# A change to a kernel

A Trainium2 kernel in raw Bass. Each change is traced through the code before it is run; then its result is given, and at the end why.

## The inputs

From the reference program:

~~~python
kernel_name = 'mk_hybrid_d1_jaxref_r4_7a97df'
~~~

The reference program's inputs, by name, type and shape:

~~~text
L0_attn_a_x: float32 [8, 512, 256]
L0_attn_a_c_attn_w: float32 [768, 256]
L0_attn_a_c_attn_b: float32 [768]
L0_attn_a_q2l_w: float32 [32, 16]
L0_attn_a_q2l_b: float32 [32]
L0_attn_a_kv2l_w: float32 [32, 16]
L0_attn_a_kv2l_b: float32 [32]
L0_attn_a_l2o_w: float32 [16, 32]
L0_attn_a_l2o_b: float32 [16]
L0_attn_a_wqk_w: float32 [32, 32]
L0_attn_a_wqk_b: float32 [32]
L0_attn_a_cproj_w: float32 [256, 256]
L0_attn_a_cproj_b: float32 [256]
L0_attn_b_gamma: float32 [256]
L0_attn_b_beta: float32 [256]
L0_attn_b_in_w: float32 [256, 1024]
L0_attn_b_conv_w: float32 [512, 4]
L0_attn_b_conv_b: float32 [512]
L0_attn_b_xproj_w: float32 [512, 96]
L0_attn_b_dt_w: float32 [64, 512]
L0_attn_b_dt_b: float32 [512]
L0_attn_b_A_log: float32 [512, 16]
L0_attn_b_D_skip: float32 [512]
L0_attn_b_conv_w_b: float32 [512, 4]
L0_attn_b_conv_b_b: float32 [512]
L0_attn_b_xproj_w_b: float32 [512, 96]
L0_attn_b_dt_w_b: float32 [64, 512]
L0_attn_b_dt_b_b: float32 [512]
L0_attn_b_A_log_b: float32 [512, 16]
L0_attn_b_D_skip_b: float32 [512]
L0_attn_b_merge_w: float32 [1024, 512]
L0_attn_b_out_w: float32 [512, 256]
L0_ffn_w_gate: float32 [704, 256]
L0_ffn_w_up: float32 [704, 256]
L0_ffn_w_down: float32 [256, 704]
~~~

## The kernel

This version passes the check below. Parts that the changes do not touch are left out, as marked.

~~~python
from contextlib import ExitStack
from itertools import chain
import numpy as np
import concourse.bass as bass
from concourse import mybir
from concourse.alu_op_type import AluOpType as ALU
ACT = mybir.ActivationFunctionType
AX = mybir.AxisListType
F32 = mybir.dt.float32
BF16 = mybir.dt.bfloat16
I32 = mybir.dt.int32
P = 128
B, T, C = 8, 512, 256
TT = T // P
CK = C // P
H, HD, L = 16, 16, 32
HPC = P // HD
# ... lines 18 to 20 left out
FT = (F + P - 1) // P
FR = F - (FT - 1) * P
FH = F // 2
BLK = 16
DI, DS, DC, DR = 512, 16, 4, 64
DT = DI // P
PAD = DC - 1
XD = DR + 2 * DS
EPS = 1e-5
NP, NQ = 2 * DT, DS // 2
# ... lines 31 to 45 stand in the diff
    def __init__(self, sem, known):
        self.sem, self.known = sem, known
        self.n = 0
        self.names = {}
    def mark(self, *name):
        self.n += 1
        if name:
            self.names[name] = self.n
        return 1
    def at(self, *name):
        return self.known.get(name, 1)
# ... lines 57 to 60 left out
    order, at, ready_t, ready_p = [], {}, {}, {}
# ... lines 62 to 124 left out
    for _ in range(visits):
        next(side)
def drain(side):
    for _ in side:
        pass
def hybrid_block(nc, known, d, out):
    with ExitStack() as ctx:
        def sb(name, shape, dt=F32):
            return ctx.enter_context(nc.sbuf_tensor("sb_" + name, shape, dt))
        def sem(name):
            return ctx.enter_context(nc.semaphore(name))
        def scratch(name, shape):
            return nc.dram_tensor(name, shape, F32, kind="Internal").ap()
        ident = sb("ident", [P, P])
        identb = sb("identb", [P, P], BF16)
        maskb = sb("maskb", [P, P], BF16)
        cos, sin = sb("cos", [P, T]), sb("sin", [P, T])
# ... lines 142 to 147 stand in the diff
        b_qk = sb("b_qk", [P, 1])
        w_v = sb("w_v", [P, CK, C])
        biases = sb("biases", [L + 1, C])
        b_v, b_proj = biases[0:1], biases[L:L + 1]
        w_proj = sb("w_proj", [P, MT, C])
        w_gu = sb("w_gu", [P, CK, 2 * F])
        w_down = sb("w_down", [P, FT, C])
# ... lines 155 to 160 left out
        neg_a = sb("neg_a", [P, 2, DT, DS])
# ... lines 162 to 180 left out
        def area(*shape, start=None, rows=P):
            if start is not None:
                place[0] = start
            n = int(np.prod(shape))
            a = place[0]
            place[0] += n
            assert place[0] <= ARENA, place[0]
            v = arena[0:rows, a:a + n]
            if len(shape) == 2:
                v = v.rearrange("p (a b) -> p a b", b=shape[1])
            if len(shape) == 3:
                v = v.rearrange("p (a b c) -> p a b c", b=shape[1], c=shape[2])
            return v
# ... lines 194 to 201 stand in the diff
        W = place[0]
        lat = [area(MT, T, start=W), area(MT, T)]
        val = area(TT * C + HD)
        at_cs = place[0]
        cs, sn = area(2, T), area(2, T)
        pr, prT = area(2, T, start=at_cs), area(3, T)
        yT, einv_wide = area(T, start=at_xT), area(T)
# ... lines 209 to 217 left out
        zs = area(DT, T)
        zraw += [zs]
        yg = arena[:, W:W + DT * T].rearrange("p (a b) -> p a b", b=T)
        qn_w, qm_w = [area(F, start=0), area(F)], [area(F), area(F)]
        wat = area(3 * CK, C)
        rows_gu = area(2 * F * CK)
        rows_d = area(CK * F)
# ... lines 225 to 239 stand in the diff
        s_kept_x, s_kept_zs = sem("residual_stored"), sem("gate_stored")
        s_kept_xc = [sem("xc_stored_0"), sem("xc_stored_1")]
        s_kept_z = [sem("dt_input_stored_0"), sem("dt_input_stored_1")]
# ... lines 243 to 250 stand in the diff
        G = Steps(sem("gpsimd_steps"), known.get("G", {}))
        def col(ap, n):
            return ap.rearrange("(a p) -> p a", p=n)
        fold_loads = [
            (wat, d["c_attn_w"].rearrange("(s p) c -> p s c", p=P)),
            (ident[:, :], d["c_ident"]), (e16[:, :], d["c_e16"]),
            (ones[0:1, :], d["c_ones"]), (ones[L:L + 1, :], d["c_ones"]),
# ... lines 258 to 291 left out
        for s, e in enumerate(("", "_b")):
            loads += [
                (w_conv[:, s], d["conv_w" + e].rearrange("(a p) k -> p a k", p=P)),
                (b_conv[:, s], col(d["conv_b" + e], P)),
# ... lines 296 to 302 stand in the diff
        def by_block(ap):
            return ap.rearrange("p (a e) -> p a e", e=BLK)
        def by_scale(scales, n):
            return scales[:, 0:n // BLK].unsqueeze(2).to_broadcast([P, n // BLK, BLK])
        def weight_rows(i):
            return rows_gu[:, i * F:i * F + F] if i < 2 * CK else rows_d[:, (i - 2 * CK) * F:(i - 2 * CK) * F + F]
        def pair(tiles, which):
# ... lines 310 to 313 left out
            return (3 + 4 * w + 2 * h + k) % 8
        def unit(K):
# ... lines 316 to 323 stand in the diff
            return 9 + 6 * t
        def lat_banks(j):
            return (SB[0], SB[1]) if j in (0, 2, 4, 5, 6) else (SB[2], SB[3])
        LAT_AT = (4, 6, 8, 10, 12, 15, 18, 20)
        def prep_bank(m):
            return SB[(2 + m) % 4]
# ... lines 330 to 336 left out
        def _(sp):
# ... lines 338 to 345 left out
            def merge(c, n):
                latest = min((c + 2 if n is None else n) - 1, B - 1)
                for v in range(MERGE_N):
                    if v == 0 and c != B - 1:
                        if latest >= 0:
# ... lines 351 to 353 left out
                            for s in range(2):
                                sp.wait_ge(s_kept_xc[s], done)
                                sp.wait_ge(s_kept_z[s], done)
                                sp.wait_ge(s_rows[s], done)
# ... lines 358 to 365 left out
            def last_loads():
                store_out(B - 2)
                sp.wait_ge(s_out, 16 * (B - 1))
                sp.dma_start(yg, kept_zs[B - 1]).then_inc(s_yg, 16)
                sp.dma_start(x[:, :, :], kept_x[B - 1]).then_inc(s_x, 16)
# ... lines 371 to 378 left out
            def prep(n):
                for v in range(PREP_N):
# ... lines 381 to 391 left out
                    for s, at_xc, at_rows, at_z in ((0, 16, 18, 23), (1, 20, 23, 26)):
# ... lines 393 to 395 left out
                        if v == at_rows:
                            sp.wait_ge(A.sem, A.at("xds", n, s))
                            sp.dma_start(rows_bc[n, s], xds[s][DR:XD]).then_inc(s_rows[s], 16)
# ... lines 399 to 416 left out
            def load_xc(g):
                b, p = divmod(g, NP)
                s, m = divmod(p, DT)
                if g >= 2:
# ... lines 421 to 454 stand in the diff
                for k in range(NU):
# ... lines 456 to 469 stand in the diff
            drain(beside(B - 1, None))
            store_out(B - 1)
            sp.wait_ge(s_out, 16 * B)
        @block.vector
        def _(v):
            def after(n):
                v.wait_ge(V.sem, n)
            def amax(src, dst, *name):
                v.tensor_reduce(dst, by_block(src), AX.X, ALU.max, apply_absolute_value=True).then_inc(V.sem, V.mark())
            def scales(amax_, s):
                after(V.n)
                v.tensor_scalar(s, amax_, 1.0 / 6.0, 1e-12, ALU.mult, ALU.max).then_inc(V.sem, V.mark())
# ... lines 482 to 492 left out
            def magic(qm_):
                after(V.n)
                v.tensor_scalar(qm_, qm_, 1.0, MAGIC, ALU.max, ALU.mult).then_inc(V.sem, V.mark())
            def add_magic(qn_, qm_):
                after(V.n)
                v.tensor_tensor(qn_, qn_, qm_, ALU.add).then_inc(V.sem, V.mark())
# ... lines 499 to 503 left out
            def moments(w):
                after(V.n)
                v.tensor_tensor(moment[:, w, 0], stats[:, w, :, 1], stats[:, w, :, 4], ALU.add).then_inc(V.sem, V.mark())
                v.tensor_tensor(moment[:, w, 1], stats[:, w, :, 1], stats[:, w, :, 4], ALU.subtract
                                ).then_inc(V.sem, V.mark())
                v.tensor_tensor(moment[:, w, 2], stats[:, w, :, 2], stats[:, w, :, 5], ALU.add).then_inc(V.sem, V.mark())
                after(V.n)
                v.tensor_scalar(less_mean[:, w], moment[:, w, 0], -0.5, None, ALU.mult).then_inc(V.sem, V.mark())
                v.scalar_tensor_tensor(moment[:, w, 3], moment[:, w, 1], 0.25, moment[:, w, 1], ALU.mult, ALU.mult
                                       ).then_inc(V.sem, V.mark())
            def variance(w, *name):
# ... lines 515 to 518 left out
                v.tensor_scalar(ve[:, w], var[:, w], EPS, None, ALU.add).then_inc(V.sem, V.mark("var", *name))
# ... lines 520 to 550 left out
            def ffn(b, f):
                for i in range(FFN_N):
# ... lines 553 to 569 left out
                    for t in range(TT):
                        d = i - tile_at(t)
                        if d == 5:
                            v.wait_ge(E.sem, E.at("up", b, f, t))
                            v.wait_ge(A.sem, A.at("silu", b, f, t))
                            v.tensor_tensor(hh.rearrange("p (a b) -> p a b", b=FH),
                                            sg.rearrange("p (a b) -> p a b", b=FH),
                                            psum[:, SB[2]:SB[3] + 1, 0:FH], ALU.mult).then_inc(V.sem, V.mark("h", b, f, t))
# ... lines 578 to 615 left out
            def attention(n):
                for i in range(ATT_N):
                    if 0 <= i - 1 < NS:
                        kind, t, o, ne = STEPS[i - 1]
                        bank = SB[(i - 1) % 3]
                        if kind == "S":
                            kl, at = (t + 1) * P, t * H + o
                            v.wait_ge(E.sem, E.at("score", n, i - 1))
                            v.tensor_reduce(nmax[:, at:at + ne],
                                            psum[:, bank, 0:ne * kl].rearrange("p (e k) -> p e k", k=kl),
                                            AX.X, ALU.max, negate=True).then_inc(V.sem, V.mark("peak", n, i - 1))
                        if kind == "T":
                            v.wait_ge(E.sem, E.at("einvT", n, t))
                            v.wait_ge(A.sem, A.at("yT", n, t))
                            v.tensor_tensor(yT, yT, psum[:, bank], ALU.mult).then_inc(V.sem, V.mark("divided", n, t))
# ... lines 631 to 646 left out
            def prep(n):
                for i in range(PREP_N):
# ... lines 649 to 651 left out
                    if i == 2:
                        v.wait_ge(G.sem, G.at("rstd", n, "prep"))
                        v.tensor_tensor(ve3[:, :], rstd[:, 1], rstd[:, 1], ALU.mult).then_inc(V.sem, V.mark())
                        after(V.n)
                        v.tensor_tensor(ve3[:, :], ve3[:, :], var[:, 1], ALU.mult).then_inc(V.sem, V.mark())
                        after(V.n)
                        v.tensor_scalar(ve3[:, :], ve3[:, :], EPS, None, ALU.add).then_inc(V.sem, V.mark("var3", n))
# ... lines 659 to 680 left out
                    yield from prep(n)
# ... lines 682 to 688 stand in the diff
                                       ALU.mult, ALU.add).then_inc(V.sem, V.mark("ycat", g))
# ... lines 690 to 695 stand in the diff
            v.memset(zerob[:, :], 0.0).then_inc(V.sem, V.mark())
# ... lines 697 to 699 left out
            v.tensor_scalar(qk17[:, :, L:2 * L:2], qk17[:, :, 1:L:2], -1.0, None, ALU.mult).then_inc(V.sem, V.mark())
            v.tensor_copy(qk17[:, :, L + 1:2 * L:2], qk17[:, :, 0:L:2]).then_inc(V.sem, V.mark("qk17"))
            v.tensor_copy(rep16.rearrange("p (h j) -> p h j", j=HD),
                          ident[0:HD, 0:HD].unsqueeze(1).to_broadcast([HD, HPC, HD])).then_inc(V.sem, V.mark("rep16"))
            v.tensor_reduce(heads_of, ident[:, :].rearrange("p (h j) -> p h j", j=HD), AX.X, ALU.max
# ... lines 705 to 711 stand in the diff
                                heads_of.unsqueeze(2).to_broadcast([P, HPC, 2 * L]), ALU.mult
                                ).then_inc(V.sem, V.mark("bd", w))
            v.wait_ge(E.sem, E.at("rep_v"))
            v.tensor_tensor(bdv, psum[:, 2, 0:HD].unsqueeze(1).to_broadcast([P, HPC, HD]),
                            heads_of.unsqueeze(2).to_broadcast([P, HPC, HD]), ALU.mult).then_inc(V.sem, V.mark("bdv"))
# ... lines 717 to 720 left out
            for i in range(3 * CK):
# ... lines 722 to 730 left out
                grid(qn_w[i % 2], qm_w[i % 2], "w", i)
# ... lines 732 to 740 stand in the diff
                side = beside(b - 1 if b >= 1 else None, b + 1 if b + 1 < B else None)
# ... lines 742 to 748 stand in the diff
                            factors, products = factors[:, ::-1], products[:, ::-1]
                        if e == 0:
                            v.wait_ge(G.sem, G.at("dBu", K))
                        v.wait_ge(A.sem, A.at("dA", K, e))
                        v.tensor_tensor_scan(products if e == 1 and shared(K) else factors, factors, products, 0.0,
# ... lines 754 to 763 stand in the diff
                    advance(side, visits[2 * k + 1])
            make_ycat(NG - 1)
            drain(beside(B - 1, None))
        @block.gpsimd
        def _(g):
# ... lines 769 to 781 left out
            def ffn(b, f):
                for i in range(FFN_N):
# ... lines 784 to 786 left out
                    for w, first in ((0, 6), (1, 10)):
                        if i == first:
                            g.wait_ge(V.sem, V.at("grid", b, f, "x", w))
                            nc.gpsimd.tensor_tensor(by_block(pair(xq, w)), by_block(qnx[w]), by_scale(qx_s[:, w], 2 * C),
                                                    ALU.mult).then_inc(G.sem, G.mark("xq", b, f, w))
# ... lines 792 to 799 left out
            def latents(n):
                for i in range(LAT_N):
# ... lines 802 to 807 left out
                    if i == 5:
                        nc.gpsimd.memset(val[:, TT * C:TT * C + HD], 0.0).then_inc(G.sem, G.mark("val_end", n))
# ... lines 810 to 815 left out
            def spread_heads(n, t, a):
                nc.gpsimd.tensor_tensor(qz[:, :, 2 * a:2 * a + 2],
                                        lat[0][:, :, t * P:t * P + P].unsqueeze(2).to_broadcast([P, MT, 2, P]),
                                        own_rows[:, 2 * a:2 * a + 2].unsqueeze(1).unsqueeze(3).to_broadcast([P, MT, 2, P]),
                                        ALU.mult).then_inc(G.sem, G.mark("qz", n, t, a))
# ... lines 821 to 850 left out
            def soft_sums(p):
                g.wait_ge(A.sem, A.at("soft_back", p))
                nc.gpsimd.tensor_tensor(soft[:, 1], soft[:, 1], soft[:, 3], ALU.add).then_inc(G.sem, G.mark("soft_sum", p))
# ... lines 854 to 888 stand in the diff
                g.wait_ge(V.sem, V.at("grid", "w", i))
                nc.gpsimd.tensor_tensor(by_block(weight_rows(i)), by_block(qn_w[i % 2]), by_scale(q_s, F), ALU.mult
# ... lines 891 to 893 left out
            soft_sums(0)
            make_dt(0)
# ... lines 896 to 898 left out
            for b in range(B):
                visits = pace(b)
                side = beside(b - 1 if b >= 1 else None, b + 1 if b + 1 < B else None)
                for k in range(NU):
                    K = b * NU + k
                    p, q = divmod(K, NQ)
                    if K + 2 < NK:
                        make_dBu(K + 2)
# ... lines 907 to 920 stand in the diff
        @block.scalar
        def _(a):
            def copy(dst, src, *name):
                nc.scalar.activation(dst, src, ACT.Copy).then_inc(A.sem, A.mark(*name))
            def normalize(w, src, dst, t, *name):
                nc.scalar.activation(dst[:, t], src[:, t], ACT.Identity, bias=shift[:, w, t:t + 1],
                                     scale=rstd[:, w, t:t + 1]).then_inc(A.sem, A.mark(*name))
# ... lines 928 to 956 left out
            def latents(n):
                for i in range(LAT_N):
# ... lines 959 to 965 left out
                    for first, m in ((15, 0), (15, 1), (18, 2), (18, 3)):
                        if i == first:
                            a.wait_ge(E.sem, E.at("qf_ps", n, m))
                            nc.scalar.activation(lat[0][:, m], psum[:, SB[2 + m % 2]], ACT.Identity, bias=b_qk[:, 0:1],
                                                 scale=SCALE).then_inc(A.sem, A.mark("qf", n, m))
# ... lines 971 to 1011 left out
            def prep(n):
                def tap(s, m):
                    nc.scalar.activation(xc[s][:, m], psum[:, prep_bank(m)], ACT.Identity, bias=b_conv[:, s, m:m + 1],
                                         scale=w_conv[:, s, m, PAD:DC]).then_inc(A.sem, A.mark("tap", n, s, m))
# ... lines 1016 to 1019 left out
                for i in range(PREP_N):
# ... lines 1021 to 1030 left out
                    if i in (6, 7):
                        k = i - 6
                        a.wait_ge(E.sem, E.at("hT_ps", n, k))
                        nc.scalar.activation(xT[:, k], psum[:, SB[k]], ACT.Identity, bias=beta[:, k:k + 1],
                                             scale=gamma[:, k:k + 1]).then_inc(A.sem, A.mark("hT", n, k))
# ... lines 1036 to 1074 left out
            nc.scalar.activation(b_qk[:, :], b_qk[:, :], ACT.Copy, scale=SCALE).then_inc(A.sem, A.mark())
# ... lines 1076 to 1089 left out
            a.wait_ge(E.sem, E.at("b_v"))
            copy(b_v, psum[0:1, 6, 0:C], "w_v")
# ... lines 1092 to 1099 stand in the diff
                    a.wait_ge(E.sem, E.at("w_gu", k, c))
                    copy(w_gu[:, k, c * T:c * T + n], psum[:, c, 0:n], "w_gu", k, c)
# ... lines 1102 to 1106 left out
            def soft_in(p):
                b, i = divmod(p, NP)
                s, m = divmod(i, DT)
# ... lines 1110 to 1116 stand in the diff
                                     ).then_inc(A.sem, A.mark("soft_abs", p))
                nc.scalar.activation(soft[:, 1], z_in, ACT.Relu, bias=b_dt[:, s, m:m + 1]
                                     ).then_inc(A.sem, A.mark("soft_relu", p))
            def soft_exp(p):
                a.wait_ge(A.sem, A.at("soft_abs", p))
                nc.scalar.activation(soft[:, 0], soft[:, 0], ACT.Exp, scale=-1.0).then_inc(A.sem, A.mark("soft_exp", p))
                a.wait_ge(A.sem, A.at("soft_exp", p))
                nc.scalar.activation(soft[:, 2], soft[:, 0], ACT.Identity, bias=1.0).then_inc(A.sem, A.mark("soft_one", p))
            def soft_ln(p):
                a.wait_ge(A.sem, A.at("soft_one", p))
                nc.scalar.activation(soft[:, 3], soft[:, 2], ACT.Ln).then_inc(A.sem, A.mark("soft_ln", p))
                a.wait_ge(A.sem, A.at("soft_ln", p))
                nc.scalar.activation(soft[:, 2], soft[:, 2], ACT.Identity, bias=minus_one[:, :]
# ... lines 1130 to 1143 stand in the diff
            factors(0, 0)
            factors(0, 1)
            for b in range(B):
                visits = pace(b)
                side = beside(b - 1 if b >= 1 else None, b + 1 if b + 1 < B else None)
                for k in range(NU):
                    K = b * NU + k
                    p, q = divmod(K, NQ)
                    advance(side, visits[2 * k])
                    if K + 1 < NK:
                        factors(K + 1, 0)
                        factors(K + 1, 1)
# ... lines 1156 to 1164 stand in the diff
        @block.tensor
        def _(pe):
            def accumulate(dst, pairs, *name):
                for i, (lhs, rhs) in enumerate(pairs):
                    mm = pe.matmul(dst, lhs, rhs, start=(i == 0), stop=(i == len(pairs) - 1))
                if name:
                    mm.then_inc(E.sem, E.mark(*name))
            def turn(dst, src, *name):
                mm = pe.transpose(dst, src, ident[0:src.shape[0], 0:src.shape[0]])
                if name:
                    mm.then_inc(E.sem, E.mark(*name))
            summing = [False]
# ... lines 1177 to 1180 left out
            def merge_tiles(c, first, end):
                for k in range(first, end):
                    pe.wait_ge(V.sem, V.at("ycat", c * NP + k))
                    if k == 0:
                        pe.wait_ge(V.sem, V.at("ffn_out", c - 1, 1, TT - 1))
                    for j in range(DT):
                        mm = pe.matmul(psum[:, SB[j]], w_merge[:, k, j * P:j * P + P], ycat[:, k],
                                       start=(k == 0), stop=(k == NP - 1))
                        if k == NP - 1:
                            mm.then_inc(E.sem, E.mark("merged", c, j))
            def merge(c, n):
                for v in range(MERGE_N):
                    if c == B - 1 and v == 0:
                        merge_tiles(c, NP - 1, NP)
                    if c is not None:
                        for i in range(3 * v, min(3 * v + 3, 2 * DT * DT)) if c != B - 1 else ():
                            j, k = divmod(i, 2 * DT)
                            if i == 0:
                                pe.wait_ge(V.sem, V.at("ycat", c * NP + NP - 2))
                                pe.wait_ge(A.sem, A.at("zraw", c + 1, 1, DT - 1))
                            if i == 2 * DT - 1:
                                pe.wait_ge(V.sem, V.at("ycat", c * NP + NP - 1))
                            mm = pe.matmul(psum[:, SB[j]], w_merge[:, k, j * P:j * P + P], ycat[:, k],
                                           start=(k == 0), stop=(k == 2 * DT - 1))
                            if k == 2 * DT - 1:
                                mm.then_inc(E.sem, E.mark("merged", c, j))
# ... lines 1207 to 1213 left out
            def ffn(b, f):
                for i in range(FFN_N):
# ... lines 1216 to 1226 left out
                    for t in range(TT):
# ... lines 1228 to 1254 left out
                        if d == 16:
                            pe.wait_ge(A.sem, A.at("hqT_sb", b, f, t, 1))
                            rows = [P] * (FT - 1) + [FR]
# ... lines 1258 to 1302 left out
            def attention(n):
                for i in range(ATT_N):
# ... lines 1305 to 1314 left out
                    if 0 <= i - 5 < NS and STEPS[i - 5][0] == "S" and mixed_with(i - 5) == i - 5:
# ... lines 1316 to 1323 left out
                        for k in range(t + 1):
                            for head, slot, e in mine:
                                r, m = HEADS[head]
                                at, c = k * C + HD * (4 * m + r), e * (t + 1) + k
                                mm = pe.matmul(psum[L * r:L * r + L, SB[4], m * P:m * P + P], val[:, at:at + L],
                                               prT[:, slot, c * P:c * P + P], start=(k == 0), stop=(k == t))
                        mm.then_inc(E.sem, E.mark("mix", n, j))
                    if i < NS:
                        kind, t, o, ne = STEPS[i]
                        bank = SB[i % 3]
                        last = before(i, "STP", 3)
                        if kind != "N" and last >= 0:
                            was, t_was = STEPS[last][0:2]
                            if was == "S":
                                pe.wait_ge(A.sem, A.at("exp", n, last))
# ... lines 1339 to 1404 left out
            def beside(c, n):
# ... lines 1406 to 1408 left out
                if n is not None:
                    yield from latents(n)
                    yield from attention(n)
                    yield from ffn(n, 0)
# ... lines 1413 to 1432 stand in the diff
            for w in range(2):
                accumulate(psum[:, 1 + 6 * w, 0:2 * L], [(rep16, qk17[0:HD, w])], "rep", w)
            pe.wait_ge(V.sem, V.at("mt17"))
            accumulate(psum[:, 2, 0:HD], [(rep16, mt17[0:HD])], "rep_v")
# ... lines 1437 to 1450 left out
            for w in range(2):
                for r in range(2):
                    for q in range(4):
                        c = (2 * w + r) * MT
                        accumulate(psum[L * q:L * q + L, 5, c:c + MT],
                                   [(qk17[:, w, r * L:r * L + L], bq17[:, w * H + q:w * H + H:4])],
                                   *(("b_lat",) if w == 1 and r == 1 and q == 3 else ()))
            pe.wait_ge(A.sem, A.at("w_lat", 0, 1, 1))
            for h in range(H):
                accumulate(psum[0:1, 6, h * HD:h * HD + HD], [(bq17[:, 2 * H + h:2 * H + h + 1], mt17)],
                           *(("b_v",) if h == H - 1 else ()))
            pe.wait_ge(A.sem, A.at("w_v"))
# ... lines 1463 to 1468 stand in the diff
                    c = i // 4
                    if k >= 1 and i % 4 == 0:
                        pe.wait_ge(A.sem, A.at("w_gu", k - 1, c))
                    turn(psum[:, c, (i % 4) * P:(i % 4) * P + P], rows_gu[:, i * C + k * P:i * C + k * P + P],
# ... lines 1473 to 1484 left out
            for b in range(B):
                visits = pace(b)
# ... lines 1487 to 1500 stand in the diff
    bf16 = mybir.dt.np(BF16)
    rates = 1.0 / 10000.0 ** (np.arange(0, L, 2, dtype=np.float32) / np.float32(L))
    angle = np.outer(np.arange(T, dtype=np.float32), rates.astype(np.float32)).astype(np.float32)
    tile4 = lambda a: np.ascontiguousarray(np.tile(np.repeat(a, 2, axis=-1).T, (P // L, 1)).astype(np.float32))
    sel = np.zeros((3, 2 * DS, 2 * DS, P), np.float32)
    for r in range(2 * DS):
# ... lines 1507 to 1527 left out
    for _ in range(2):
# ... lines 1529 to 1535 left out
~~~

## The check

Each version is built for the chip and then run in the instruction-level simulator with its race detector on. The run must end, and the outputs must be finite and agree with the reference within bounds. A version can fail by a data race, a semaphore race, a deadlock, NaN or inf, wrong values, a read of memory that it has not written, or a refusal by the build. The simulator fills memory that was never written with NaN and refuses most reads of bytes that still belong to an earlier tile.

## Change 1, to the kernel above

~~~diff
--- before.py
+++ after.py
@@ -31,15 +31,17 @@
 NU = NP * NQ
 NK = B * NU
 NG = B * NP
-SLOTS, BS, CS = 4, 2, 3
-ADDED, SHARED = range(21, 43), tuple(range(15, NU, 2))
+SLOTS, US, RS = 4, 2, 3
+CT = P // DS
+QG = P // L
+ND = 2 * B
+SHARED = tuple(range(15, NU, 2))
 YB = 2
 SB = (3, 4, 5, 6, 7)
 SCALE = float(L) ** -0.5
 NEG = -1e30
 MAGIC = 1.5 * 2.0 ** 22
 EXPONENT = 0x7F800000
-LEAST, MOST = -1e-22, 1e25
 TIE = 1.0 - 2.0 ** -22
 EXP_SET = "natural_log_exp_and_others"
 class Steps:
@@ -142,6 +144,7 @@
         ones = sb("ones", [L + 1, P])
         zerob = sb("zerob", [P, P], BF16)
         e16 = sb("e16", [1, 17])
+        w_sum = sb("w_sum", [P, QG * (L + CT)])
         w_lat = [[sb(f"w_lat{w}{r}", [P, CK, HL]) for r in range(2)] for w in range(2)]
         b_lat = sb("b_lat", [P, 2 * 2 * MT])
         w_qk = sb("w_qk", [P, P])
@@ -194,8 +197,10 @@
         ycat = area(2 * DT, T, start=0)
         soft = area(4, T)
         zt = soft[:, 3]
-        dt, u, xcr = area(2, T), area(2, T), area(2, T)
-        rows_b, rows_c = [area(2, T) for _ in range(BS)], [area(2, T) for _ in range(CS)]
+        dt, u = soft[:, 0], soft[:, 1]
+        xcr = area(2, T)
+        rows_u, rows_dt = [area(2, T) for _ in range(US)], [area(2, T) for _ in range(RS)]
+        bt, ct = area(2, T), area(2, T)
         dBu = [area(2, T) for _ in range(SLOTS)]
         at_xT = place[0]
         xT, xh, xq = area(CK, T), area(TT, C), area(TT, C)
@@ -225,15 +230,16 @@
         qk17, bq17 = area(2, 2 * L, rows=17), area(3 * H, rows=17)
         kv2l_a, l2oT, mt17 = area(17, rows=L), area(HD, rows=L), area(HD, rows=17)
         lob = area(HD, rows=1)
-        rep16, heads_of = area(P, rows=HD), area(HPC)
+        rep16, heads_of, channel_of = area(P, rows=HD), area(HPC), area(CT)
         bd, bdv = [area(HPC, 2 * L), area(HPC, 2 * L)], area(HPC, HD)
-        a_log = area(2, DT * DS)
+        a_log, a_log_nc = area(P), area(P)
         psum = ctx.enter_context(nc.psum_tensor("banks", [P, 8, T], F32))
         rows_bc = scratch("rows_bc", (B, 2, 2 * DS, T))
         kept_x = scratch("kept_x", (B, P, TT, C))
         kept_zs = scratch("kept_zs", (B, P, DT, T))
         kept_xc = scratch("kept_xc", (B, 2, P, DT, T))
         kept_z = scratch("kept_z", (B, 2, P, DT, T))
+        kept_dt, kept_u = scratch("kept_dt", (NG, P, T)), scratch("kept_u", (NG, P, T))
         s_fold, s_mid, s_w = sem("fold_weights_loaded"), sem("front_weights_loaded"), sem("weights_loaded")
         s_xin, s_out = sem("x_loaded"), sem("out_stored")
         s_rows = [sem("b_c_rows_stored_0"), sem("b_c_rows_stored_1")]
@@ -243,8 +249,11 @@
         s_x, s_yg = sem("residual_loaded"), sem("gate_loaded")
         s_zt = sem("dt_input_loaded")
         s_xcr = [sem("xc_loaded_0"), sem("xc_loaded_1")]
-        s_b = [sem(f"b_spread_{i}") for i in range(BS)]
-        s_c = [sem(f"c_spread_{i}") for i in range(CS)]
+        s_kept_dt, s_kept_u = sem("dt_stored"), sem("u_stored")
+        s_u = [sem(f"u_spread_{i}") for i in range(US)]
+        s_dt = [sem(f"dt_spread_{i}") for i in range(RS)]
+        s_bt = [sem(f"b_states_{i}") for i in range(2)]
+        s_ct = [sem(f"c_states_{i}") for i in range(2)]
         V = Steps(sem("vector_steps"), known.get("V", {}))
         A = Steps(sem("scalar_steps"), known.get("A", {}))
         E = Steps(sem("tensor_steps"), known.get("E", {}))
@@ -296,7 +305,7 @@
                 (w_x[:, s], d["xproj_w" + e].rearrange("(a p) n -> p a n", p=P)),
                 (w_dt[:, s], d["dt_w" + e]),
                 (b_dt[:, s], col(d["dt_b" + e], P)),
-                (a_log[:, s].rearrange("p (a n) -> p a n", n=DS), d["A_log" + e].rearrange("(a p) n -> p a n", p=P)),
+                (a_log[DT * DS * s:DT * DS * s + DT * DS], d["A_log" + e].rearrange("(a c) n -> a (c n)", c=CT)),
                 (d_skip[:, s], col(d["D_skip" + e], P)),
             ]
         FOLD, MID, LOADED = 16 * len(fold_loads), 16 * len(mid_loads), 16 * len(loads)
@@ -316,8 +325,12 @@
             b, k = divmod(K, NU)
             p, q = divmod(k, NQ)
             return b, p, q, p // DT, p % DT
-        def added(K):
-            return K < NK - NU and K % NU in ADDED
+        def row_block(q, e):
+            return QG * ((2 * q + e) % QG) + q // 2
+        def last_of(gd):
+            return (gd + 1) * DT * NQ - 1
+        def summed(K):
+            return E.at("summed", K // 2)
         def shared(K):
             return K >= NK - NU and K % NU in SHARED
         def tile_at(t):
@@ -421,34 +434,54 @@
                     sp.wait_ge(V.sem, V.at("ycat", g - 2))
                 sp.wait_ge(s_kept_xc[s], 16 * (b + 1))
                 sp.dma_start(xcr[:, g % 2], kept_xc[b, s, :, m]).then_inc(s_xcr[g % 2], 16)
-            def spread_b(K):
-                b, p, q, s, m = unit(K)
-                if m == 0 and q == 0:
-                    sp.wait_ge(s_rows[s], 16 * (b + 1))
-                if K >= BS:
-                    sp.wait_ge(G.sem, G.at("dBu", K - BS))
-                rows = rows_bc[b, s, 2 * q:2 * q + 2]
-                sp.dma_start(rows_b[K % BS], rows.unsqueeze(0).to_broadcast([P, 2, T])).then_inc(s_b[K % BS], 16)
-            def spread_c(K):
-                b, p, q, s, m = unit(K)
-                if m == 0 and q == 0:
-                    sp.wait_ge(s_rows[s], 16 * (b + 1))
-                if K >= CS and shared(K - CS):
-                    sp.wait_ge(V.sem, V.at("hc", K - CS, 0))
-                    sp.wait_ge(G.sem, G.at("hc", K - CS))
-                elif K >= CS:
-                    sp.wait_ge(V.sem, V.at("hc", K - CS, 1))
-                rows = rows_bc[b, s, DS + 2 * q:DS + 2 * q + 2]
-                sp.dma_start(rows_c[K % CS], rows.unsqueeze(0).to_broadcast([P, 2, T])).then_inc(s_c[K % CS], 16)
+            def store_dt(g):
+                sp.wait_ge(G.sem, G.at("dt", g))
+                sp.dma_start(kept_dt[g], dt).then_inc(s_kept_dt, 16)
+            def store_u(g):
+                sp.wait_ge(G.sem, G.at("u", g))
+                sp.dma_start(kept_u[g], u).then_inc(s_kept_u, 16)
+            def over_states(kept, q, e):
+                r = CT * row_block(q, e)
+                return kept[r:r + CT].unsqueeze(0).to_broadcast([DS, CT, T])
+            def spread_u(K):
+                g, q = divmod(K, NQ)
+                if q == 0:
+                    sp.wait_ge(s_kept_u, 16 * (g + 1))
+                if K >= US:
+                    sp.wait_ge(G.sem, G.at("dBu", K - US))
+                for e in range(2):
+                    sp.dma_start(rows_u[K % US][:, e], over_states(kept_u[g], q, e)).then_inc(s_u[K % US], 16)
+            def spread_dt(K):
+                g, q = divmod(K, NQ)
+                if q == 0:
+                    sp.wait_ge(s_kept_dt, 16 * (g + 1))
+                if K >= RS:
+                    sp.wait_ge(A.sem, A.at("dA", K - RS, 1))
+                for e in range(2):
+                    sp.dma_start(rows_dt[K % RS][:, e], over_states(kept_dt[g], q, e)).then_inc(s_dt[K % RS], 16)
+            def load_states(gd):
+                b, s = divmod(gd, 2)
+                sp.wait_ge(s_rows[s], 16 * (b + 1))
+                if gd >= 2:
+                    sp.wait_ge(G.sem, G.at("dBu", last_of(gd - 2)))
+                sp.dma_start(bt[:, gd % 2], rows_bc[b, s, 0:DS].unsqueeze(1).to_broadcast([DS, CT, T])
+                             ).then_inc(s_bt[gd % 2], 16)
+                if gd >= 2:
+                    sp.wait_ge(V.sem, V.at("hc", last_of(gd - 2), 1))
+                sp.dma_start(ct[:, gd % 2], rows_bc[b, s, DS:2 * DS].unsqueeze(1).to_broadcast([DS, CT, T])
+                             ).then_inc(s_ct[gd % 2], 16)
             drain(beside(None, 0))
             load_xc(0)
-            for K in range(BS):
-                spread_b(K)
-            for K in range(CS):
-                spread_c(K)
-            for K in range(BS, BS + 2):
-                spread_b(K)
+            load_states(0)
+            store_dt(0)
+            for K in range(RS):
+                spread_dt(K)
+            store_u(0)
+            for K in range(US):
+                spread_u(K)
             load_z(1)
+            for K in range(US, US + 2):
+                spread_u(K)
             for b in range(B):
                 visits = pace(b)
                 side = beside(b - 1 if b >= 1 else None, b + 1 if b + 1 < B else None)
@@ -456,14 +489,19 @@
                     K = b * NU + k
                     g, q = divmod(K, NQ)
                     advance(side, visits[2 * k])
-                    if K + BS + 2 < NK:
-                        spread_b(K + BS + 2)
-                    if K + CS < NK:
-                        spread_c(K + CS)
+                    if K + US + 2 < NK:
+                        spread_u(K + US + 2)
+                    if K + RS < NK:
+                        spread_dt(K + RS)
                     if q == 0 and g + 1 < NG:
                         load_xc(g + 1)
+                    if g + 1 < NG and q == 3:
+                        store_dt(g + 1)
+                        store_u(g + 1)
                     if q == NQ - 2 and g + 2 < NG:
                         load_z(g + 2)
+                    if K % (DT * NQ) == DT * NQ - 4 and K + 4 < NK:
+                        load_states((K + 4) // (DT * NQ))
                     if K == NK - NU + EARLY_MERGE[0]:
                         last_loads()
                     advance(side, visits[2 * k + 1])
@@ -682,7 +720,7 @@
             def make_ycat(g):
                 b, p = divmod(g, NP)
                 s, m = divmod(p, DT)
-                v.wait_ge(E.sem, E.at("summed", g * NQ + NQ - 1))
+                v.wait_ge(E.sem, summed(g * NQ + NQ - 1))
                 if p == 0 and b >= 1:
                     v.wait_ge(E.sem, E.at("merged", b - 1, DT - 1))
                 v.scalar_tensor_tensor(ycat[:, p], xcr[:, g % 2], d_skip[:, s, m:m + 1], psum[:, YB],
@@ -690,6 +728,7 @@
             v.memset(w_qk[:, :], 0.0).then_inc(V.sem, V.mark())
             v.memset(w_proj[:, :, :], 0.0).then_inc(V.sem, V.mark())
             v.memset(own_rows[:, :], 0.0).then_inc(V.sem, V.mark())
+            v.memset(w_sum[:, :], 0.0).then_inc(V.sem, V.mark())
             after(V.n)
             for r in range(4):
                 v.memset(own_rows[L * r:L * r + L, r:r + 1], 1.0).then_inc(V.sem, V.mark())
@@ -705,7 +744,11 @@
                             ).then_inc(V.sem, V.mark("heads_of"))
             v.wait_ge(E.sem, E.at("mt17"))
             v.tensor_copy(mt17, psum[0:17, 0, 0:HD]).then_inc(V.sem, V.mark("mt17"))
-            v.wait_ge(V.sem, V.at("heads_of"))
+            v.tensor_reduce(channel_of, ident[:, :].rearrange("p (n c) -> p c n", c=CT), AX.X, ALU.max
+                            ).then_inc(V.sem, V.mark("channel_of"))
+            v.wait_ge(V.sem, V.at("channel_of"))
+            v.tensor_copy(w_sum[:, :].rearrange("p (o x) -> p o x", x=L + CT)[:, :, 0:CT],
+                          channel_of.unsqueeze(1).to_broadcast([P, QG, CT])).then_inc(V.sem, V.mark("w_sum"))
             for w in range(2):
                 v.wait_ge(E.sem, E.at("rep", w))
                 v.tensor_tensor(bd[w], psum[:, 1 + 6 * w, 0:2 * L].unsqueeze(1).to_broadcast([P, HPC, 2 * L]),
@@ -732,9 +775,10 @@
                 advance(front, 4)
             advance(front, LAT_N + ATT_N - 1 - 4 * 3 * CK)
             v.wait_ge(s_w, LOADED)
+            v.tensor_copy(a_log_nc.rearrange("p (n c) -> p n c", c=CT), a_log.rearrange("p (c n) -> p n c", n=DS)
+                          ).then_inc(V.sem, V.mark("a_log"))
             v.wait_ge(A.sem, A.at("rates"))
-            v.tensor_scalar(neg_a[:, :, :, :], neg_a[:, :, :, :], -1.0, LEAST, ALU.mult, ALU.min
-                            ).then_inc(V.sem, V.mark("neg_a"))
+            v.tensor_scalar(neg_a[:, :, :, :], neg_a[:, :, :, :], -1.0, None, ALU.mult).then_inc(V.sem, V.mark("neg_a"))
             drain(front)
             for b in range(B):
                 visits = pace(b)
@@ -742,7 +786,8 @@
                 for k in range(NU):
                     K = b * NU + k
                     g, q = divmod(K, NQ)
-                    back = g % NP >= DT
+                    gd = g // DT
+                    back = gd % 2 == 1
                     for e in range(2):
                         factors, products = psum[:, e], dBu[K % SLOTS][:, e]
                         if back:
@@ -754,10 +799,10 @@
                                              ALU.mult, ALU.add).then_inc(V.sem, V.mark("scan", K, e))
                     advance(side, visits[2 * k])
                     for e in range(1 if shared(K) else 2):
-                        if e == 0:
-                            v.wait_ge(s_c[K % CS], 16 * (K // CS + 1))
+                        if e == 0 and K % (DT * NQ) == 0:
+                            v.wait_ge(s_ct[gd % 2], 16 * (gd // 2 + 1))
                         v.wait_ge(V.sem, V.at("scan", K, e))
-                        v.tensor_tensor(dBu[K % SLOTS][:, e], psum[:, e], rows_c[K % CS][:, e], ALU.mult
+                        v.tensor_tensor(dBu[K % SLOTS][:, e], psum[:, e], ct[:, gd % 2], ALU.mult
                                         ).then_inc(V.sem, V.mark("hc", K, e))
                     if q == 0 and g >= 1:
                         make_ycat(g - 1)
@@ -854,35 +899,27 @@
                 nc.gpsimd.tensor_tensor(soft[:, 0], soft[:, 0], soft[:, 2], ALU.subtract
                                         ).then_inc(G.sem, G.mark("soft_rest", p))
             def make_dt(p):
-                if p >= 2:
-                    g.wait_ge(A.sem, A.at("dA", (p - 2) * NQ + NQ - 1, 1))
                 g.wait_ge(G.sem, G.at("soft_rest", p))
-                nc.gpsimd.tensor_tensor(dt[:, p % 2], soft[:, 0], soft[:, 1], ALU.add).then_inc(G.sem, G.mark("dt", p))
+                nc.gpsimd.tensor_tensor(dt, soft[:, 0], soft[:, 1], ALU.add).then_inc(G.sem, G.mark("dt", p))
             def make_u(p):
-                edge = 0 if p % NP < DT else T - 1
                 g.wait_ge(G.sem, G.at("dt", p))
                 g.wait_ge(s_xcr[p % 2], 16 * (p // 2 + 1))
-                nc.gpsimd.tensor_tensor(u[:, p % 2], dt[:, p % 2], xcr[:, p % 2], ALU.mult).then_inc(G.sem, G.mark("u", p))
-                g.wait_ge(G.sem, G.at("u", p))
-                nc.gpsimd.memset(dt[:, p % 2, edge:edge + 1], MOST).then_inc(G.sem, G.mark("edge", p))
+                nc.gpsimd.tensor_tensor(u, dt, xcr[:, p % 2], ALU.mult).then_inc(G.sem, G.mark("u", p))
             def make_dBu(K):
-                p = K // NQ
-                g.wait_ge(s_b[K % BS], 16 * (K // BS + 1))
+                gd = K // (DT * NQ)
+                g.wait_ge(s_u[K % US], 32 * (K // US + 1))
                 if K >= SLOTS:
-                    g.wait_ge(E.sem, E.at("summed", K - SLOTS))
-                if K % NQ == 0:
-                    g.wait_ge(G.sem, G.at("u", p))
-                nc.gpsimd.tensor_tensor(dBu[K % SLOTS], u[:, p % 2].unsqueeze(1).to_broadcast([P, 2, T]), rows_b[K % BS],
+                    g.wait_ge(E.sem, summed(K - SLOTS))
+                if K % (DT * NQ) == 0:
+                    g.wait_ge(s_bt[gd % 2], 16 * (gd // 2 + 1))
+                nc.gpsimd.tensor_tensor(dBu[K % SLOTS], rows_u[K % US], bt[:, gd % 2].unsqueeze(1).to_broadcast([P, 2, T]),
                                         ALU.mult).then_inc(G.sem, G.mark("dBu", K))
             def weigh_state(K):
+                gd = K // (DT * NQ)
                 g.wait_ge(V.sem, V.at("scan", K, 1))
-                g.wait_ge(s_c[K % CS], 16 * (K // CS + 1))
-                nc.gpsimd.tensor_tensor(dBu[K % SLOTS][:, 1], dBu[K % SLOTS][:, 1], rows_c[K % CS][:, 1], ALU.mult
+                g.wait_ge(s_ct[gd % 2], 16 * (gd // 2 + 1))
+                nc.gpsimd.tensor_tensor(dBu[K % SLOTS][:, 1], dBu[K % SLOTS][:, 1], ct[:, gd % 2], ALU.mult
                                         ).then_inc(G.sem, G.mark("hc", K))
-            def add_states(K):
-                g.wait_ge(V.sem, V.at("hc", K, 1))
-                nc.gpsimd.tensor_tensor(dBu[K % SLOTS][:, 0], dBu[K % SLOTS][:, 0], dBu[K % SLOTS][:, 1], ALU.add
-                                        ).then_inc(G.sem, G.mark("pair", K))
             front = beside(None, 0)
             advance(front, MERGE_N + 1)
             for i in range(3 * CK):
@@ -907,14 +944,11 @@
                     if shared(K):
                         weigh_state(K)
                     advance(side, visits[2 * k])
-                    if added(K):
-                        add_states(K)
                     if p + 1 < NG:
+                        if q == 2:
+                            soft_sums(p + 1)
+                            make_dt(p + 1)
                         if q == 3:
-                            soft_sums(p + 1)
-                        if q == 4:
-                            make_dt(p + 1)
-                        if q == 5:
                             make_u(p + 1)
                     advance(side, visits[2 * k + 1])
             drain(beside(B - 1, None))
@@ -1092,8 +1126,9 @@
             front = beside(None, 0)
             advance(front, MERGE_N + LAT_N + ATT_N)
             a.wait_ge(s_w, LOADED)
-            nc.scalar.activation(neg_a[:, :, :, :].rearrange("p s a n -> p (s a n)"),
-                                 a_log.rearrange("p s n -> p (s n)"), ACT.Exp).then_inc(A.sem, A.mark("rates"))
+            a.wait_ge(E.sem, E.at("a_log"))
+            nc.scalar.activation(neg_a[:, :, :, :].rearrange("p s a n -> p (s a n)"), psum[:, 2, T - P:T], ACT.Exp
+                                 ).then_inc(A.sem, A.mark("rates"))
             for k in range(CK):
                 for c in range(3):
                     n = min(T, 2 * F - c * T)
@@ -1110,7 +1145,8 @@
                 z_in = zt if p >= 1 else zraw[0][:, 0]
                 if p >= 1:
                     a.wait_ge(s_zt, 16 * p)
-                    a.wait_ge(G.sem, G.at("dt", p - 1))
+                    a.wait_ge(s_kept_dt, 16 * p)
+                    a.wait_ge(s_kept_u, 16 * p)
                 else:
                     a.wait_ge(A.sem, A.at("zraw", 0, 0, 0))
                 nc.scalar.activation(soft[:, 0], z_in, ACT.Abs, bias=b_dt[:, s, m:m + 1]
@@ -1130,14 +1166,15 @@
                                      ).then_inc(A.sem, A.mark("soft_back", p))
             def factors(K, e):
                 b, p, q, s, m = unit(K)
-                if q == 0 and e == 0:
-                    a.wait_ge(G.sem, G.at("edge", K // NQ))
+                j = row_block(q, e)
+                if e == 0:
+                    a.wait_ge(s_dt[K % RS], 32 * (K // RS + 1))
                 if K >= 1 and e == 1 and shared(K - 1):
                     a.wait_ge(V.sem, V.at("scan", K - 1, e))
                 elif K >= 1:
                     a.wait_ge(V.sem, V.at("hc", K - 1, e))
-                nc.scalar.activation(psum[:, e], dt[:, (K // NQ) % 2], ACT.Exp,
-                                     scale=neg_a[:, s, m, 2 * q + e:2 * q + e + 1]).then_inc(A.sem, A.mark("dA", K, e))
+                nc.scalar.activation(psum[:, e], rows_dt[K % RS][:, e], ACT.Exp, scale=neg_a[:, s, m, j:j + 1]
+                                     ).then_inc(A.sem, A.mark("dA", K, e))
             soft_in(0)
             soft_exp(0)
             soft_ln(0)
@@ -1156,9 +1193,8 @@
                     if p + 1 < NG:
                         if q == 0:
                             soft_in(p + 1)
+                            soft_exp(p + 1)
                         if q == 1:
-                            soft_exp(p + 1)
-                        if q == 2:
                             soft_ln(p + 1)
                     advance(side, visits[2 * k + 1])
             drain(beside(B - 1, None))
@@ -1413,20 +1449,20 @@
                     yield from prep(n)
             def state_sum(K):
                 g, q = divmod(K, NQ)
-                if q == 0 and g >= 1:
+                o = q // 2
+                if o == 0 and g >= 1:
                     pe.wait_ge(V.sem, V.at("ycat", g - 1))
-                if added(K):
-                    pe.wait_ge(G.sem, G.at("pair", K))
-                last = 0 if added(K) else 1
-                for e in range(last + 1):
-                    if e == 1 and shared(K):
-                        pe.wait_ge(G.sem, G.at("hc", K))
-                    elif not added(K):
-                        pe.wait_ge(V.sem, V.at("hc", K, e))
-                    mm = pe.matmul(psum[:, YB], ident[:, :], dBu[K % SLOTS][:, e],
-                                   start=(q == 0 and e == 0), stop=(q == NQ - 1 and e == last))
-                mm.then_inc(E.sem, E.mark("summed", K))
-                summing[0] = q < NQ - 1
+                for k in (K, K + 1):
+                    if shared(k):
+                        pe.wait_ge(G.sem, G.at("hc", k))
+                pe.wait_ge(V.sem, V.at("hc", K + 1, 0 if shared(K + 1) else 1))
+                for k in (K, K + 1):
+                    for e in range(2):
+                        r = L * ((2 * k + e) % QG)
+                        mm = pe.matmul(psum[r:r + L, YB], w_sum[:, L * o:L * o + L], dBu[k % SLOTS][:, e],
+                                       start=(o == 0), stop=(o == QG - 1))
+                mm.then_inc(E.sem, E.mark("summed", K // 2))
+                summing[0] = o < QG - 1
             pe.wait_ge(s_fold, FOLD)
             accumulate(psum[0:17, 0, 0:HD], [(kv2l_a, l2oT), (e16[:, :], lob)], "mt17")
             pe.wait_ge(V.sem, V.at("rep16"))
@@ -1463,6 +1499,8 @@
             pe.wait_ge(s_mid, MID)
             front = beside(None, 0)
             advance(front, MERGE_N + LAT_N + ATT_N)
+            pe.wait_ge(V.sem, V.at("a_log"))
+            turn(psum[:, 2, T - P:T], a_log_nc, "a_log")
             pe.wait_ge(G.sem, G.at("wq", 2 * CK - 1))
             for k in range(CK):
                 for i in range(2 * F // P):
@@ -1487,14 +1525,14 @@
                 side = beside(b - 1 if b >= 1 else None, b + 1 if b + 1 < B else None)
                 for k in range(NU):
                     K = b * NU + k
-                    if K >= 1:
-                        state_sum(K - 1)
+                    if K >= 2 and K % 2 == 0:
+                        state_sum(K - 2)
                     advance(side, visits[2 * k])
                     advance(side, visits[2 * k + 1])
                     if b == B - 1 and k in EARLY_MERGE:
                         i = EARLY_MERGE.index(k)
                         merge_tiles(b, i + 2 if i else 0, i + 3)
-            state_sum(NK - 1)
+            state_sum(NK - 2)
             drain(beside(B - 1, None))
         return {"V": V.table(), "A": A.table(), "E": E.table(), "G": G.table()}
 def constants():
~~~

### Trace

1. Hunks in order.
- Constants: US=2, RS=3, CT=8, QG=4; ADDED, LEAST, MOST removed.
- New SBUF w_sum [128,160].
- Arena: dt, u alias soft[:,0], soft[:,1]; rows_u, rows_dt, bt, ct replace rows_b, rows_c; channel_of, a_log_nc added.
- DRAM kept_dt, kept_u; semaphores s_kept_dt, s_kept_u, s_u, s_dt, s_bt, s_ct.
- a_log load: 64 rows per direction.
- Helpers row_block, last_of, summed.
- SP: store_dt/u, spread_u/dt, load_states; prologue and loop.
- VectorE: make_ycat wait, w_sum build, a_log copy, neg_a, ct read.
- GpSimd: make_dt, make_u, make_dBu, weigh_state; edge memset and add_states removed.
- ScalarE: rates from psum[:, 2, 384:512]; soft_in waits; factors; soft schedule.
- TensorE: state_sum over pairs into bank 2 quadrants; a_log transpose into bank 2; loop calls.

2. Arena size. Old: ycat 4096 + soft 2048 + 3072 + 2048 + 3072 + dBu 4096 = 18432 elements. New: 4096 + 2048 + xcr 1024 + rows_u 2048 + rows_dt 3072 + bt, ct 2048 + 4096 = 18432. at_xT is unchanged. w_sum adds 640 bytes per partition; the SBUF total cannot be formed.

3. Layout. Partition p = 8n + c. `over_states` broadcasts to [DS, CT, T] with state outer, and bt, ct broadcast state rows over c. `channel_of` is 1 where p % 8 == c. Its blocks sit at w_sum columns 0, 40, 80, 120. The windows `L*o:L*o+L` start at 0, 32, 64, 96, so the offsets are 8o. The output row is 32·((2q+e)%4) + 8·(q//2) + c, which equals 8·row_block + c. For q=5, e=1: row_block = 12+2 = 14, rows 112–119; r = 96, o = 2, rows 112–119. They agree.

4. Rates. A_log [512,16] becomes 64 rows of (c n), row = 16m + j. The copy reorders to (n c), and the transpose gives partition 8n + c, column 64s + 16m + j, which is `neg_a[:, s, m, j]`. The scan starts from 0.0, so the first factor multiplies zero and the removed edge memset and LEAST clamp are not needed.

5. Accumulation in bank 2. Pair o=0 issues four `start` matmuls at r = 0, 32, 64, 96. The Trainium skill, PSUM — Partial Sum Buffer, states that groups in different quadrants of one bank are independent. Each quadrant gets one start and three additions. The wait on `("ycat", g - 1)` at o == 0 protects the previous read. w_sum is zeroed, `after(V.n)` follows, and its mark precedes every hc mark that TensorE waits on.

6. Aliased dt and u. `make_dt` waits soft_rest and `make_u` waits dt before it overwrites soft[:,1]. `soft_in(p)` waits `s_kept_dt` and `s_kept_u` at 16p, so stores 0..p−1 have read those bytes before ScalarE rewrites them. Store p depends on soft_in(p), so one DMA at most is in flight on each semaphore. The removed wait on G dt(p−1) is implied by the store's own wait.

7. Ring semaphores. s_u[0]: K=0 waits 32, K=2 waits 64, K=510 waits 8192. spread_u(K) is held by dBu(K−2), which itself waited for the full count. s_dt: K=3 waits 64 on slot 0, and its DMAs are held by dA(0,1). Can `V.at("hc", last_of(gd-2), 1)` name a missing mark and fall back to 1? The largest gd is 15, last_of(13) = 447 < NK−NU = 448, so that unit is never shared and the mark exists.

8. Cycles. GpSimd trip K=2 runs make_dBu(4), needing summed pair 0, issued at the top of TensorE trip 2 after hc(1). hc(1) needs rows_dt(1) and dBu(1) from the prologue. SP trip q=3 stores dt(g+1), u(g+1), made on GpSimd trips q=2 and q=3. GpSimd trip q=3 first needs rows_u for q=5, spread on SP trip q=1. The first readers of the stores are spread_u on trip q=4 and spread_dt on trip q=5. Shared units are odd, so G hc(K−1) precedes make_dBu on trip K. After the last trip: state_sum(510) marks pair 255, which make_ycat(63) awaits. load_states(2) waits s_rows at K=60. The side generators and load_z's waits are left out. The printed lines form no cycle.

9. DMA operands. The destinations are [128,512] SBUF slices, each element named once. The sources repeat through a zero stride on the DRAM side, with a contiguous last dim. Whether dma_start accepts a [16,8,512] source against a [128,512] destination, the Trainium skill does not say.

10. The a_log transpose. TensorE runs `pe.wait_ge(V.sem, V.at("a_log"))`, then `turn(psum[:, 2, T - P:T], a_log_nc, "a_log")`. The earlier VectorE read of bank 2 (bdv) has a lower mark than a_log, so that side is ordered. ScalarE waits `E.at("a_log")` and reads bank 2, all 128 partitions, marking rates.

11. What follows on TensorE? It waits `G.at("wq", 2 * CK - 1)`, then runs `turn(psum[:, c, (i % 4) * P:...])` with `c = i // 4`. ScalarE copies `for c in range(3)` with n = min(T, 2F − cT), so c reaches 2: i=8 writes bank 2, columns 0:128. The only wait in that loop is `if k >= 1 and i % 4 == 0`, on A w_gu. For k=0 nothing waits on ScalarE.

12. Does the wq wait carry rates? The printed GpSimd weight step waits `V.at("grid", "w", i)`, and those grid marks come before the a_log copy on VectorE. Only neg_a waits on rates, and it comes later. The last printed TensorE wait on ScalarE is w_v, earlier than rates. So the ScalarE read of bank 2, columns 384:512, and the TensorE write of bank 2 from i=8, k=0 have no order between them. F is left out. If 2F ≤ 1408 the columns are disjoint; if 2F ≥ 1536, i=11 overwrites the same bytes. The same PSUM page states that two engines on one bank × quadrant collide even at disjoint columns, and that PSUM is to be guarded by bank. Before the change rates read SBUF, so this pair is new.

13. Remaining reuse. a_log and a_log_nc may lie under rows_dt. spread_dt(0) follows store_dt(0), G dt(0) and soft_back(0), which is marked after rates, itself after the transpose's read. That reuse is ordered.

14. Weighing. Indices, ring counts and the steady loop hold on the printed lines. The one unclosed pair is step 12: the missing order exists on every schedule and lies in the setup, before the scan loop. Eight transposes separate the two accesses, so an actual overlap in time is only possible, and a check by address alone could miss disjoint columns. The source shape in step 9 is an open point without evidence. The forecast is a data race, reported as a PSUM bank conflict on bank 2 between the rates activation and the k=0 w_gu transposes.

Verdict before the run: it fails with a data race (chance of passing: 35 in 100).

### Result

The version failed with a data race.

~~~text
PsumBankConflict: PSUM bank conflict (core 0): Activation READ(banks) and the earlier PE WRITE(banks) both use PSUM bank 2, partitions 0-31, and nothing orders them: the earlier instruction is PE instruction #581 and engine Activation is only synchronized with PE instructions through #570.
Prior Instruction I-24441 :  PE Matmult out=[dt.float32@banks_set+1280:[[4096, 128], [1, 128]]] in=[dt.float32@sb_ident_set:[[128, 128], [1, 128]], dt.float32@sb_arena_set+6912:[[29200, 128], [1, 128]]] start_tensor_calc=True stop_tensor_calc=True is_transpose=True tile_size=(128, 128) tile_position=(0, 0)  update:S[tensor_steps]++1
Current Instruction I-16610 : ACT Activation wait:S[tensor_steps]>=165 out=[dt.float32@sb_neg_a_set:[[128, 128], [1, 128]]] in=[dt.float32@banks_set+1408:[[4096, 128], [1, 128]], 0, 1, 0] func=ActivationFunctionType.Exp  update:S[scalar_steps]++1
~~~

## Trying a fix

Steps 11 and 12 found this fault. Offset 1280 is bank 2, column 256, the k=0 transpose with i=10. Activation reads offset 1408, column 384, after `tensor_steps` 165, covering PE only through #570, while that transpose is #581. TensorE must wait for `rates` before the w_gu transposes.

~~~diff
--- before.py
+++ after.py
@@ -1502,4 +1502,5 @@
             pe.wait_ge(V.sem, V.at("a_log"))
             turn(psum[:, 2, T - P:T], a_log_nc, "a_log")
+            pe.wait_ge(A.sem, A.at("rates"))
             pe.wait_ge(G.sem, G.at("wq", 2 * CK - 1))
             for k in range(CK):
~~~

The wait puts every w_gu transpose after the ScalarE read of bank 2. It adds no cycle: rates needs only the weight loads, earlier ScalarE work and the a_log transpose, which TensorE issues before the wait. No memory or count changes. What remains is a second fault hidden by this early stop, such as the quadrant sums, the repeated-source DMAs or the left-out `load_z` waits. The printed lines show none, so a pass is more likely. Chance of passing: 77 in 100.

The patched version passed the check.

The pass confirms that this one wait orders the pair and that the check finds no second fault; the patched version was not run on a chip. The patch cures the fault and keeps the whole change. It gives up the overlap of `rates` with the k=0 transposes, i=0 to 7 in banks 0 and 1 included. "TensorE must wait" there is too strong: the same wait just before i=8 would do.

## Why change 1 failed

The deciding rule is in the Trainium skill, PSUM — Partial Sum Buffer: accesses by two engines to one bank × quadrant must be ordered, whatever the columns. In the kernel before the change, `rates` read `a_log` from SBUF, so these transposes had no such neighbour. By that page, a chip on which the two overlap in time raises `PSUM_COLLISION` and can read wrong values into `neg_a` (not run).

The trace in hindsight. Steps 11 and 12 decided it, by the real cause: no ScalarE wait at k=0.

Step 12 has one false sentence: "The last printed TensorE wait on ScalarE is w_v". `advance(front, ...)` runs `attention` afterwards, with its wait on `A.at("exp", n, last)`. That mark also precedes `rates`, so the finding stands.

The result settles that 2F = 1408 (the transpose reads arena offset 6912 = 4F + 1536 + 10 · 256), so the columns are disjoint; that the check goes by bank (step 14's doubt); and that the reported write is i=10, one of i=8 to 10. The build accepts step 9's source shape, which the patched version keeps. Steps 8 and 12 rested partly on left-out lines. The trace named no second fault, and the run of the patched version showed none.

To carry over. When a change parks a new result in the free columns of a PSUM bank, list the other engines' accesses to the quadrants of that bank, before and after, and check that each is ordered against the new accesses, by its own wait or through a chain of others, above all on a loop's first trip, where a `k >= 1` guard skips the wait.
